# A change to a kernel

A Trainium2 kernel in raw Bass. Each change is traced through the code before it is run; then its result is given, and at the end why.

## The inputs

From the reference program:

~~~python
kernel_name = 'mk_decoder_preln_d2_seqx_r4_c4dda0'
~~~

The reference program's inputs, by name, type and shape:

~~~text
x: float32 [16, 100, 256]
ctx_1024: float32 [16, 361, 256]
mask_BxS2_ik1: int32 [16, 361]
L0_attn_ln1_g: float32 [256]
L0_attn_ln1_b: float32 [256]
L0_attn_Wq: float32 [256, 1024]
L0_attn_bq: float32 [1024]
L0_attn_Wk: float32 [256, 1024]
L0_attn_bk: float32 [1024]
L0_attn_Wv: float32 [256, 1024]
L0_attn_bv: float32 [1024]
L0_attn_Wg: float32 [256, 1024]
L0_attn_bg: float32 [1024]
L0_attn_decay_logit: float32 [16]
L0_attn_Wo: float32 [1024, 256]
L0_attn_bo: float32 [256]
L0_attn_ln2_g: float32 [256]
L0_attn_ln2_b: float32 [256]
L0_attn_W1: float32 [256, 1024]
L0_attn_b1: float32 [1024]
L0_attn_W2: float32 [1024, 256]
L0_attn_b2: float32 [256]
L0_xattn_Wq: float32 [256, 16, 64]
L0_xattn_bq: float32 [16, 64]
L0_xattn_Wk: float32 [256, 16, 64]
L0_xattn_bk: float32 [16, 64]
L0_xattn_Wv: float32 [256, 16, 64]
L0_xattn_bv: float32 [16, 64]
L0_xattn_Wo: float32 [16, 64, 256]
L0_xattn_bo: float32 [256]
L0_ffn_weight: float32 [256, 256]
L0_ffn_bias: float32 [256]
L0_ffn_delta_w: float32 [256, 8]
L0_ffn_delta_act: float32 [1]
L1_attn_W_attn: float32 [768, 256]
L1_attn_b_attn: float32 [768]
L1_attn_W_proj: float32 [256, 256]
L1_attn_b_proj: float32 [256]
L1_attn_rel_emb: float32 [32, 16]
L1_xattn_Wq: float32 [256, 256]
L1_xattn_Wk: float32 [256, 256]
L1_xattn_Wv: float32 [256, 256]
L1_ffn_w_gate: float32 [768, 256]
L1_ffn_w_up: float32 [768, 256]
L1_ffn_w_down: float32 [256, 768]
~~~

## The kernel

This version passes the check below. Parts that the changes do not touch are left out, as marked.

~~~python
from contextlib import ExitStack, contextmanager
import numpy as np
import concourse.bass as bass
from concourse import mybir
ALU = mybir.AluOpType
ACT = mybir.ActivationFunctionType
F32 = mybir.dt.float32
I32 = mybir.dt.int32
I16 = mybir.dt.int16
U16 = mybir.dt.uint16
F32R = mybir.dt.float32r
AX_X = mybir.AxisListType.X
AXES_XY = mybir.AxisListType.XY
ds = bass.ds
B, T, D = 16, 100, 256
S = 361
P = 128
KD = D // P
H, DH = 16, 64
C = H * DH
KC = C // P
DH1 = D // H
G = 4
NG = B // G
N = G * T
# ... lines 26 to 30 left out
SP = S + S % 2
EPS = 1e-5
ROUND = 12582912.0
EXPONENT = 0x7F800000
BUCKETS, MAX_DISTANCE = 32, 128
LINE = 2 * T - 1
MASKED = -1e30
# ... lines 38 to 44 stand in the diff
    _n += _rows
NV = _n
def chained(*parts):
    for part in parts:
        yield from part
def vec_col(vec, name, c):
    return vec[:, COL[name] + c:COL[name] + c + 1]
class Chain:
    def __init__(self, engine, sem):
        self.engine, self.sem, self.base, self.n = engine, sem, 0, 0
    def link(self, instruction):
        instruction.then_inc(self.sem, 1)
        self.n += 1
        self.engine.wait_ge(self.sem, self.base + self.n)
    @contextmanager
    def rounds(self, i, count, per, first=0):
        before = self.base + self.n
        self.base, self.n = i * per + (before - first * per), 0
        yield
        assert self.n == per, f"a round links {self.n} ops, not {per}"
        self.base, self.n = before + count * per, 0
def decoder_kernel(nc, a, out):
    with ExitStack() as ctx:
        def sem(name):
            return ctx.enter_context(nc.semaphore(name))
        def sb(name, shape, dt=F32, scope=ctx):
            return scope.enter_context(nc.sbuf_tensor(name, shape, dt))
        bank = [ctx.enter_context(nc.psum_tensor(f"bank{k}", [P, 512], F32)) for k in range(8)]
        ident = sb("ident", [P, P])
        ones = sb("ones", [1, P])
        eps = sb("eps", [P, 1])
# ... lines 76 to 81 left out
        zT = sb("zT", [P, KD, B * T])
        vec = sb("vec", [P, NV])
# ... lines 84 to 87 left out
        stats_all = sb("stats_all", [T, B, 6])
# ... lines 89 to 101 left out
        delta2 = sb("delta2", [P, KD * 8 + 1])
# ... lines 103 to 114 stand in the diff
        with ExitStack() as s:
# ... lines 116 to 164 left out
                rel = sb("rel", [BUCKETS + 1, H], scope=s2)
# ... lines 166 to 202 left out
            fscale = sb("fscale", [T, G * 8], scope=s)
# ... lines 204 to 209 left out
        xc = sb("xc", [P, G, NS, D], scope=ahead)
        mask_i = sb("mask_i", [T, G, S], I32, scope=ahead)
        with ExitStack() as s:
            relb = sb("relb", [T, 4, 4, T], scope=s)
# ... lines 214 to 229 stand in the diff
            mask_n = sb("mask_n", [T, G, S], scope=s)
# ... lines 231 to 267 left out
        scratch = nc.dram_tensor("line_scratch", [H, LINE], F32, kind="Internal").ap()
        parked = nc.dram_tensor("parked_weights", [9, P, 512], F32, kind="Internal").ap()
        vec_in, small_in, bias_in = sem("vec_in"), sem("small_in"), sem("bias_in")
# ... lines 271 to 275 left out
        line_in, relb_in = sem("line_in"), sem("relb_in")
        dve_link, act_link, pool_link = sem("dve_link"), sem("act_link"), sem("pool_link")
# ... lines 278 to 288 left out
        ln_z, ln_t, ln_done = sem("ln_z"), sem("ln_t"), sem("ln_done")
# ... lines 290 to 293 left out
        xa_s, xa_max, xa_exp, xa_r, xa_p = sem("xa_s"), sem("xa_max"), sem("xa_exp"), sem("xa_r"), sem("xa_p")
# ... lines 295 to 305 stand in the diff
        x1_t, x1_ca, x1_cd, x1_q, x1_qc, x1_s, x1_m = (sem("x1_t"), sem("x1_ca"), sem("x1_cd"), sem("x1_q"), sem("x1_qc"),
# ... lines 307 to 315 left out
        VEC_DMAS = len(VECTORS) + 2
# ... lines 317 to 323 stand in the diff
                jobs.append((kind, what, blocks, raw, count, need))
            for k in range(KD):
                add("qk", k, [raw6[:, m, k * P:(k + 1) * P] for m in range(4)], raw6_in, 16)
# ... lines 327 to 341 left out
        JOBS = side_jobs()
        PARK_JOBS = [j for j, job in enumerate(JOBS) if job[0] == "park"]
        JOBS_AT = {(0, 2): (0, 1), (0, 3): (2, 3), (0, 4): (4,), (0, 6): (5, 6)}
        for _g in range(1, NG):
# ... lines 346 to 353 stand in the diff
        def in_slots(engine, slot, rounds=None):
# ... lines 355 to 362 left out
        HALF = N // 2
        PARTS = B * T // HALF
        GATE, UP, PRODUCT, OUTPUT = 1, 2, 3, 4
# ... lines 366 to 371 left out
        TURN = {0: 4, 1: NG + 5, 2: 2 * NG + 6, 3: 2 * NG + 7, 4: 2 * NG + 8}
# ... lines 373 to 383 left out
        def in_pairs(engine, slot, rounds=None):
# ... lines 385 to 396 left out
        def _(sp):
            def load_rows(g):
                sp.dma_start(x[:, G * g:G * g + G, :], a["x"][G * g:G * g + G].rearrange("b t d -> t b d")).then_inc(x_in[min(g, 1)], 16)
            def load_half(name, dst, half, count):
                cols = slice(512 * half, 512 * half + 512)
# ... lines 402 to 415 left out
            load_raw("L1_attn_W_attn", raw6[:], raw6_in)
# ... lines 417 to 428 stand in the diff
            sp.wait_ge(prep_t, 4)
            load_raw("L0_ffn_weight", raw2[:], raw2_in)
            sp.wait_ge(prep_c, 5)
            sp.dma_start(scratch, line[:]).then_inc(line_in, 16)
# ... lines 433 to 457 left out
# ... lines 458 to 464 stand in the diff
                    sp.dma_start(w[:, k, 0:512], parked[3 * n + k]).then_inc(park_in, 16)
# ... lines 466 to 477 stand in the diff
                    src, m = src.rearrange("a s d -> (a s) d"), m.rearrange("a s -> (a s)")
                for k, (k0, n) in enumerate(KS):
                    sp.dma_start(xc[0:n, r, k, :], src[k0:k0 + n, :]).then_inc(xc_in[r], 16)
                sp.dma_start(mask_i[:, r, :], m.partition_broadcast(T)).then_inc(xc_in[r], 16)
            for r in range(G):
                load_1(r, r)
            with sp.Fori(0, NG - 1) as g:
# ... lines 485 to 491 left out
# ... lines 492 to 499 stand in the diff
            def split(high, low, whole, done):
# ... lines 501 to 504 left out
                nc.gpsimd.tensor_tensor(low, whole, high.bitcast(F32), ALU.subtract).then_inc(done, 1)
# ... lines 506 to 542 left out
            for n, part in enumerate((cxTh[:, :, :, S:], cxTl[:, :, :, S:])):
                nc.gpsimd.memset(part.bitcast(F32), 0.0).then_inc(xa_zero, 1)
# ... lines 545 to 548 left out
            nc.gpsimd.tensor_tensor(oTl[:], bv, oTh[:].bitcast(F32), ALU.subtract).then_inc(xa_bv, 1)
# ... lines 550 to 558 stand in the diff
                nc.gpsimd.tensor_copy(high[:], w[:]).then_inc(f1_w, 1)
                pool.wait_ge(f1_w, 2 * n + 1)
                nc.gpsimd.tensor_tensor(low[:], w[:], high[:].bitcast(F32), ALU.subtract).then_inc(f1_w, 1)
# ... lines 562 to 564 left out
            nc.gpsimd.tensor_tensor(dnl[:], wdown[:], dnh[:].bitcast(F32), ALU.subtract).then_inc(f1_w, 1)
        @block.tensor
        def _(pe):
# ... lines 568 to 593 left out
            def side_job(j):
                kind, what, blocks, raw, count, need = JOBS[j]
# ... lines 596 to 600 left out
                if j > 1:
# ... lines 602 to 608 stand in the diff
# ... lines 609 to 617 left out
            def project(n, kinds):
                c = n % KC
                cols = slice(c * P, (c + 1) * P)
# ... lines 621 to 862 left out
            with pe.Fori(0, NG) as g:
# ... lines 864 to 866 left out
                pe.wait_ge(ff_x, g + 1)
                for t in range(G):
# ... lines 869 to 871 left out
# ... lines 872 to 979 stand in the diff
# ... lines 980 to 1086 left out
        def _(act):
            def deviation(turn):
                act.wait_ge(var_ready, turn)
                nc.scalar.activation(std, moments[:, :, 1], ACT.Sqrt, bias=eps[0:T, :]).then_inc(std_ready, 1)
            def column(name, c):
                return vec[:, COL[name] + c:COL[name] + c + 1]
            def all_deviations(turn):
                act.wait_ge(var_ready, turn)
                nc.scalar.activation(std_all[:], moments_all[:, :, 1], ACT.Sqrt, bias=eps[0:T, :]).then_inc(std_ready, 1)
            act.dma_start(ident[:], a["identity"]).then_inc(vec_in, 16)
# ... lines 1097 to 1103 stand in the diff
                          a["L0_ffn_delta_w"].rearrange("(k p) n -> p k n", p=P)).then_inc(small_in, 16)
            act.dma_start(delta[:, KD * 8:], a["L0_ffn_delta_act"].partition_broadcast(P)).then_inc(small_in, 16)
            act.dma_start(onehot[:], a["bucket_onehot"]).then_inc(small_in, 16)
            act.dma_start(rel[0:BUCKETS, :], a["L1_attn_rel_emb"]).then_inc(small_in, 16)
# ... lines 1108 to 1137 left out
            def keys_gates(n):
# ... lines 1139 to 1144 left out
                nc.scalar.activation(gate0[:, n % 2, :], bank[G_BANK0][:, 0:N], ACT.Sigmoid,
                                     bias=column("L0_attn_bg", c)).then_inc(l0_ga, 1)
            def sums_out(g, summed, name):
# ... lines 1148 to 1151 left out
                for m in range(KD):
                    act.wait_ge(summed, KD * KC * g + KD * (KC - 1) + m + 1)
                    nc.scalar.activation(full[:, m, :], bank[SUM_BANK0 + m][:, 0:N], ACT.Identity,
                                         bias=column(name, m)).then_inc(l0_sc, 1)
            def job_out(j):
                kind, what = JOBS[j][0:2]
# ... lines 1158 to 1166 stand in the diff
                    ins = nc.scalar.copy(parking[:, what, 0:512], src[:, 0:512])
# ... lines 1168 to 1170 left out
            def weights_high(landed, count, high, w, cols):
                act.wait_ge(landed, count)
                nc.scalar.copy(high[:, :, cols], w[:, :, cols]).then_inc(l0_wh, 1)
            first_deviations(1, 0, 1)
            weights_high(wa_in[0], 16, wk0h, wk0, slice(0, 512))
            weights_high(wa_in[1], 16, wg0h, wg0, slice(0, 512))
# ... lines 1177 to 1183 stand in the diff
                    keys_gates(0)
                    weights_high(wo_in, 16, wo0h, wo0, slice(0, D))
# ... lines 1186 to 1303 left out
            with act.Fori(0, NG) as g:
                deviation(TURN[1] + g + 1)
                for k in range(KD):
# ... lines 1307 to 1359 stand in the diff
                there, c, o = step(2)
                if there:
# ... lines 1362 to 1364 left out
                    nc.scalar.copy(pxT[0:n, o, 2, :], bank[5][0:n, 2 * T:3 * T]).then_inc(x1_pc, 1)
# ... lines 1366 to 1438 left out
        def _(dve):
# ... lines 1440 to 1462 left out
            def all_rows(turn, src=None):
                if src is None:
                    link(nc.vector.memset(pause[:, 3:4], 0.0))
                else:
                    for b in range(B):
                        ins = nc.vector.bn_stats(stats_all[:, b, :], src[:, b, :])
                    link(ins)
                for b in range(B):
                    ins = nc.vector.bn_aggr(moments_all[:, b, :], stats_all[:, b, :])
                ins.then_inc(var_ready, 1)
                dve.wait_ge(std_ready, turn)
                link(nc.vector.reciprocal(rstd_all[:], std_all[:]))
            def all_normalized(group):
                for b in range(G * group, G * group + G):
                    ins = nc.vector.tensor_scalar(z[:, b, :], x[:, b, :], moments_all[:, b, 0:1], rstd_all[:, b:b + 1],
                                                  ALU.subtract, ALU.mult)
# ... lines 1479 to 1486 stand in the diff
# ... lines 1487 to 1602 left out
            for g in range(NG):
# ... lines 1604 to 1611 left out
                for c in range(2, KC):
# ... lines 1613 to 1617 left out
                    if g == 0:
# ... lines 1619 to 1624 left out
                        if c == 4:
                            second_variances(3, 1, NG)
                            weights_low(6, w2l, w2, w2h, slice(0, D))
# ... lines 1628 to 1633 stand in the diff
# ... lines 1634 to 1637 left out
                for m in range(KD):
                    dve.wait_ge(l0_st, KD * 2 * g + m + 1)
                    part = zg[:, :, m * P:(m + 1) * P]
# ... lines 1641 to 1662 left out
                else:
# ... lines 1664 to 1670 stand in the diff
                return nc.vector.scalar_tensor_tensor(dst, src, bias, high.bitcast(F32), ALU.add, ALU.subtract)
            def added(b):
                dve.wait_ge(xa_wo, b + 2)
                row = x[:, ds(b, 1), :].rearrange("p a d -> p (a d)")
                link(nc.vector.tensor_tensor(row, bank[7][0:T, 0:D], row, ALU.add))
                nc.vector.tensor_tensor(row, row, bo1[:], ALU.add).then_inc(xa_x, 1)
# ... lines 1677 to 1752 left out
            def products_added(g):
                for t in range(G):
                    dve.wait_ge(ff_mm, G * g + t + 1)
                    row = row_of(x, g, t)
                    link(nc.vector.tensor_tensor(row, bank[4 + t][0:T, 0:D], row, ALU.add))
                    ins = nc.vector.tensor_tensor(row, row, bffn[:], ALU.add)
                ins.then_inc(ff_x, 1)
            dve.sem_inc(ff_x, 1)
            quantized(0)
            with dve.Fori(1, NG) as g, chain.rounds(g, NG - 1, 2 + 1 + 11 + G, 1):
                dve.wait_ge(ff_t, KD * g)
                quantized(g)
# ... lines 1765 to 1837 stand in the diff
                there, c, o = step(1)
                if there:
                    dve.wait_ge(x1_mask, c + 1)
                    dve.wait_ge(x1_s, c + 1)
                    nc.vector.tensor_tensor(sx[:, o, :], bank[4][0:T, 0:S], mask_f[:, o, :], ALU.mult).then_inc(x1_r, 1)
                    dve.wait_ge(x1_r, c + 1)
                    link(nc.vector.tensor_tensor(sx[:, o, :], sx[:, o, :], mask_n[:, o, :], ALU.add))
                    nc.vector.tensor_reduce(nmx2[:, o:o + 1], sx[:, o, :], AX_X, ALU.max, negate=True).then_inc(x1_m, 1)
# ... lines 1846 to 2023 left out
~~~

## The check

Each version is built for the chip and then run in the instruction-level simulator with its race detector on. The run must end, and the outputs must be finite and agree with the reference within bounds. A version can fail by a data race, a semaphore race, a deadlock, NaN or inf, wrong values, a read of memory that it has not written, or a refusal by the build. The simulator fills memory that was never written with NaN and refuses most reads of bytes that still belong to an earlier tile.

## Change 1, to the kernel above

~~~diff
--- before.py
+++ after.py
@@ -38,7 +38,7 @@
 MASK_FILL = -99999.0
 VECTORS = [("L0_attn_ln1_g", 2), ("L0_attn_ln1_b", 2), ("L0_attn_bq", 8), ("L0_attn_bk", 8), ("L0_attn_bv", 8),
            ("L0_attn_bg", 8), ("L0_attn_ln2_g", 2), ("L0_attn_ln2_b", 2), ("L0_attn_b1", 8),
-           ("L0_attn_bo", 2), ("L0_attn_b2", 2), ("L0_xattn_bq", 8), ("L0_xattn_bk", 8), ("L0_xattn_bv", 8)]
+           ("L0_attn_bo", 2), ("L0_attn_b2", 2), ("L0_xattn_bq", 8), ("L0_xattn_bk", 8), ("L0_xattn_bv", 8), ("L1_attn_b_attn", 4)]
 COL, _n = {}, 0
 for _name, _rows in VECTORS:
     COL[_name] = _n
@@ -103,12 +103,13 @@
         late = ExitStack()
         bo1 = sb("bo1", [T, D], scope=late)
         bffn = sb("bffn", [T, D], scope=late)
-        wq1 = sb("wq1", [P, KD, 4 * P], scope=late)
-        wk1 = sb("wk1", [P, KD, 4 * P], scope=late)
+        wq1 = sb("wq1", [P, KD, D], scope=late)
+        wk1 = sb("wk1", [P, KD, D], scope=late)
         wv1 = sb("wv1", [P, KD, D], scope=late)
         wproj = sb("wproj", [P, KD, D], scope=late)
-        bq1 = sb("bq1", [P, 4], scope=late)
-        bk1 = sb("bk1", [P, 4], scope=late)
+        bq1 = sb("bq1", [P, KD], scope=late)
+        bk1 = sb("bk1", [P, KD, 2], scope=late)
+        parity = sb("parity", [P, 2], scope=late)
         wqk = sb("wqk", [P, KD, D], scope=late)
         wvx = sb("wvx", [P, KD, D], scope=late)
         wffn = sb("wffn", [P, KD, D], scope=late)
@@ -214,16 +215,15 @@
             bproj = sb("bproj", [T, D], scope=s)
             bv1 = sb("bv1", [T, D], scope=s)
             mirror = sb("mirror", [T, T], scope=s)
-            zTb = sb("zTb", [P, KD, 2 * T], scope=s)
-            q1T = sb("q1T", [P, 4, 2 * T], scope=s)
-            k1z = sb("k1z", [P, 4, 4, 2 * T], scope=s)
-            v1 = sb("v1", [T, 2, H, DH1 + 1], scope=s)
-            s1 = sb("s1", [T, 2, H, T], scope=s)
-            p1T = sb("p1T", [T, 2, H, T], scope=s)
-            mx1 = sb("mx1", [T, 2, H], scope=s)
-            rs1 = sb("rs1", [T, 2, H], scope=s)
-            y1 = sb("y1", [T, 2, D], scope=s)
-            y1T = sb("y1T", [P, 2, KD, T], scope=s)
+            q1T = sb("q1T", [P, 2, KD, 2 * T], scope=s)
+            k1z = sb("k1z", [P, 2, KD, 2, 2, T], scope=s)
+            v1z = sb("v1z", [T, 2, 8, 2, 2 * DH1], scope=s)
+            ones1 = sb("ones1", [T, 2, 2 * DH1], scope=s)
+            s1 = sb("s1", [T, 2, 4, 4 * T], scope=s)
+            p1T = sb("p1T", [T, 2, 4, 4 * T], scope=s)
+            mx1 = sb("mx1", [T, 2, 4, 4], scope=s)
+            rs1 = sb("rs1", [P, 2, KD * T], scope=s)
+            y1T = sb("y1T", [P, 2, KD * T], scope=s)
         with ExitStack() as s:
             xcT = sb("xcT", [P, G, KD, S], scope=s)
             mask_f = sb("mask_f", [T, G, S], scope=s)
@@ -295,11 +295,10 @@
         xa_t, xa_pT, xa_av, xa_oh, xa_ol = sem("xa_t"), sem("xa_pT"), sem("xa_av"), sem("xa_oh"), sem("xa_ol")
         xa_wo, xa_x = sem("xa_wo"), sem("xa_x")
         ff_q, ff_t, ff_c, ff_mm, ff_x = sem("ff_q"), sem("ff_t"), sem("ff_c"), sem("ff_mm"), sem("ff_x")
-        a1_zb, a1_qk, a1_sb, a1_s, a1_sum, a1_max = (sem("a1_zb"), sem("a1_qk"), sem("a1_sb"), sem("a1_s"), sem("a1_sum"),
-                                                     sem("a1_max"))
-        a1_exp, a1_t, a1_ca, a1_cd, a1_av = sem("a1_exp"), sem("a1_t"), sem("a1_ca"), sem("a1_cd"), sem("a1_av")
-        a1_v, a1_vm, a1_rb, a1_kb = sem("a1_v"), sem("a1_vm"), sem("a1_rb"), sem("a1_kb")
-        a1_y, a1_yt, a1_yc, a1_pr, a1_x, a1_ones = sem("a1_y"), sem("a1_yt"), sem("a1_yc"), sem("a1_pr"), sem("a1_x"), sem("a1_ones")
+        a1_rb, a1_sb, a1_ones, a1_bias, a1_rows = sem("a1_rb"), sem("a1_sb"), sem("a1_ones"), sem("a1_bias"), sem("a1_rows")
+        a1_qk, a1_kb, a1_qb, a1_vm, a1_v = sem("a1_qk"), sem("a1_kb"), sem("a1_qb"), sem("a1_vm"), sem("a1_v")
+        a1_s, a1_sum, a1_max, a1_sub, a1_exp = sem("a1_s"), sem("a1_sum"), sem("a1_max"), sem("a1_sub"), sem("a1_exp")
+        a1_t, a1_ca, a1_av, a1_y, a1_pr, a1_x = sem("a1_t"), sem("a1_ca"), sem("a1_av"), sem("a1_y"), sem("a1_pr"), sem("a1_x")
         xc_in = [sem(f"xc_in{r}") for r in range(G)]
         x1_mask = sem("x1_mask")
         x1_r = sem("x1_r")
@@ -317,7 +316,8 @@
         SMALL_DMAS = 4
         STEPS = NG * KC
         K_BANK0, G_BANK0, V_BANK0, Q_BANK0, SUM_BANK0, SIDE_BANK0 = 0, 1, 2, 3, 4, 6
-        BIAS_DMAS = 2 + 8
+        BIAS_DMAS = 2
+        RELB_DMAS = 3 + 8
         def side_jobs():
             jobs = []
             def add(kind, what, blocks, raw=None, count=0, need=0):
@@ -346,8 +346,8 @@
             for _c in range(3):
                 JOBS_AT[_g, 4 + _c] = (PARK_JOBS[3 * (_g - 1) + _c],)
         JOBS_AT[NG - 1, 3] = (PARK_JOBS[6] - 1,)
-        PAIRS, SETS = B // 2, range(8)
-        SB, TB = [0, 1, 2, 3, 4, 7, 0, 1], [4, 7, 2, 3, 4, 7, 2, 3]
+        PAIRS = B // 2
+        TB, Y_BANK, QK_BANK = (4, 5), 6, 7
         def steps(g, r):
             first, over = isinstance(g, int) and g == 0, isinstance(g, int) and g == NG
             return lambda lag: (not (first and r < lag) and not (over and r >= lag), G * g + (r - lag), (r - lag) % G)
@@ -417,12 +417,6 @@
             load_raw("L1_attn_W_proj", raw2[:], raw2_in)
             for name, dst in (("L0_xattn_bo", bo1), ("L0_ffn_bias", bffn)):
                 sp.dma_start(dst[:], a[name].partition_broadcast(T)).then_inc(bias_in, 16)
-            battn = a["L1_attn_b_attn"]
-            sp.wait_ge(memsets, 4)
-            for k, dst in enumerate((bq1, bk1)):
-                for j in range(4):
-                    src = battn[k * D:(k + 1) * D].rearrange("(c j d) -> j d c", j=4, d=DH1)[j]
-                    sp.dma_start(dst[32 * j:32 * j + DH1, :], src, allow_slow_non_contiguous=True).then_inc(bias_in, 16)
             sp.wait_ge(prep_t, 3)
             for n, name in enumerate(("L1_xattn_Wq", "L1_xattn_Wk", "L1_xattn_Wv")):
                 load_raw(name, raw6[:, 2 * n:2 * n + 2, :], raw6_in)
@@ -458,7 +452,14 @@
             with sp.Fori(1, B) as b:
                 sp.wait_ge(xa_ct, KD * b)
                 load_ctx(ds(b, 1))
-            sp.wait_ge(ff_x, NG + 1)
+            sp.wait_ge(xa_x, B + 1)
+            sp.dma_start(mirror[:], a["mirror"]).then_inc(relb_in, 16)
+            for j in range(4):
+                for c in range(2):
+                    src = bass.AP(tensor=scratch.tensor, offset=(8 * c + 2 * j) * LINE, ap=[[1, T], [LINE, 2], [1, T]])
+                    sp.dma_start(relb[:, j, 2 * c:2 * c + 2, :], src).then_inc(relb_in, 16)
+            sp.dma_start(bproj[:], a["L1_attn_b_proj"].partition_broadcast(T)).then_inc(relb_in, 16)
+            sp.dma_start(bv1[:], a["L1_attn_b_attn"][2 * D:3 * D].partition_broadcast(T)).then_inc(relb_in, 16)
             sp.wait_ge(park_out, 16 * 9)
             for n, w in enumerate((wup, wgate)):
                 for k in range(KD):
@@ -466,12 +467,6 @@
                 sp.dma_start(w[:, :, 512:], parked[3 * n + 2].rearrange("p (k n) -> p k n", k=KD)).then_inc(park_in, 16)
             for i in range(3):
                 sp.dma_start(wdown[:, 2 * i:2 * i + 2, :], parked[6 + i].rearrange("p (k n) -> p k n", k=2)).then_inc(park_in, 16)
-            sp.dma_start(bproj[:], a["L1_attn_b_proj"].partition_broadcast(T)).then_inc(relb_in, 16)
-            sp.dma_start(bv1[:], battn[2 * D:3 * D].partition_broadcast(T)).then_inc(relb_in, 16)
-            sp.dma_start(mirror[:], a["mirror"]).then_inc(relb_in, 16)
-            for j in range(4):
-                src = bass.AP(tensor=scratch.tensor, offset=j * LINE, ap=[[1, T], [4 * LINE, 4], [1, T]])
-                sp.dma_start(relb[:, j], src).then_inc(relb_in, 16)
             def load_1(b, r):
                 src, m = a["ctx_1024"][b], a["mask_BxS2_ik1"][b]
                 if len(src.shape) == 3:
@@ -492,8 +487,7 @@
             sp.wait_ge(out_done, 16 * PARTS)
         @block.gpsimd
         def _(pool):
-            for n, (tile, value) in enumerate(((ones[:], 1.0), (eps[:], EPS), (bq1[:], 0.0), (bk1[:], 0.0),
-                                               (rel[BUCKETS:BUCKETS + 1, :], 1.0), (wq1[:], 0.0), (wk1[:], 0.0))):
+            for n, (tile, value) in enumerate(((ones[:], 1.0), (eps[:], EPS), (rel[BUCKETS:BUCKETS + 1, :], 1.0))):
                 nc.gpsimd.memset(tile, value).then_inc(memsets, 1)
                 pool.wait_ge(memsets, n + 1)
             links = 0
@@ -550,9 +544,21 @@
             pool.wait_ge(xa_wh, 3)
             nc.gpsimd.tensor_tensor(wxol[:], wxo[:], wxoh[:].bitcast(F32), ALU.subtract).then_inc(xa_bv, 1)
             pool.wait_ge(ff_x, NG + 1)
-            nc.gpsimd.memset(v1[:], 1.0).then_inc(a1_ones, 1)
-            pool.wait_ge(a1_ones, 1)
-            nc.gpsimd.memset(k1z[:], 0.0).then_inc(a1_ones, 1)
+            for n, (part, value) in enumerate(((v1z[:], 0.0), (ones1[:, 0, 0:DH1], 1.0), (ones1[:, 1, DH1:], 1.0),
+                                               (ones1[:, 0, DH1:], 0.0), (ones1[:, 1, 0:DH1], 0.0))):
+                nc.gpsimd.memset(part, value).then_inc(a1_ones, 1)
+                pool.wait_ge(a1_ones, n + 1)
+            pool.wait_ge(relb_in, 16 * RELB_DMAS)
+            for g in range(NG):
+                pool.wait_ge(ln_z, NG + g + 1)
+                rows_g = x[:, G * g:G * g + G, :]
+                nc.gpsimd.tensor_tensor(rows_g, rows_g, bproj[:].unsqueeze(1).broadcast_to([T, G, D]), ALU.add).then_inc(a1_rows, 1)
+            for b in range(B):
+                for j in range(4):
+                    pool.wait_ge(a1_max, 4 * b + j + 1)
+                    heads = s1[:, b % 2, j, :].rearrange("q (h k) -> q h k", h=4)
+                    nc.gpsimd.tensor_tensor(heads, heads, mx1[:, b % 2, j, :].unsqueeze(2).broadcast_to([T, 4, T]),
+                                            ALU.subtract).then_inc(a1_sub, 1)
             pool.wait_ge(a1_x, B + 1)
             pool.wait_ge(park_in, 16 * 9)
             for n, (high, low, w) in enumerate(((wgh, wgl, wgate), (wuh, wul, wup))):
@@ -602,7 +608,7 @@
                     pe.wait_ge(prep_c, j - 1)
                 if kind == "line":
                     pe.wait_ge(small_in, 16 * SMALL_DMAS)
-                    pe.wait_ge(memsets, 7)
+                    pe.wait_ge(memsets, 3)
                     mm = pe.matmul(o[0:H, 0:LINE], rel[:], onehot[:], start=True, stop=True)
                 elif kind == "product":
                     for m in range(KD):
@@ -872,108 +878,110 @@
                     mm.then_inc(ff_mm, 1)
             pe.wait_ge(ff_x, NG + 1)
             all_transposes(2)
-            pe.wait_ge(relb_in, 112)
-            pe.wait_ge(bias_in, 16 * BIAS_DMAS)
-            pe.wait_ge(a1_ones, 2)
+            pe.wait_ge(relb_in, 16 * RELB_DMAS)
             for j in range(4):
-                mm = pe.matmul(bank[j][0:T, 0:4 * T], mirror[:], relb[:, j].rearrange("q c k -> q (c k)"), start=True, stop=True)
+                mm = pe.matmul(bank[j][0:T, 0:4 * T], mirror[:], relb[:, j].rearrange("q h k -> q (h k)"), start=True, stop=True)
             mm.then_inc(a1_rb, 1)
-            pe.wait_ge(a1_sb, 1)
-            def queries_keys(i, r):
-                w = (wk1, wq1)[r // 2]
-                for m in range(2):
-                    c = 2 * (r % 2) + m
+            def keys_projected(i):
+                if i:
+                    pe.wait_ge(a1_qb, i)
+                for c in range(KD):
                     for k in range(KD):
-                        mm = pe.matmul(bank[r][:, m * 2 * T:(m + 1) * 2 * T], w[:, k, c * P:(c + 1) * P],
-                                       zT[:, k, ds(2 * T * i, 2 * T)], start=(k == 0), stop=(k == KD - 1))
-                        if m < 1 or k < KD - 1:
-                            yield
+                        mm = pe.matmul(bank[QK_BANK][:, 2 * T * c:2 * T * (c + 1)], wk1[:, k, c * P:(c + 1) * P],
+                                       zT[:, k, 2 * T * i:2 * T * (i + 1)], start=(k == 0), stop=(k == KD - 1))
                 mm.then_inc(a1_qk, 1)
-                yield
-            def values(i):
-                pe.wait_ge(a1_zb, i + 1)
-                for p in range(2):
+            def queries_projected(i):
+                pe.wait_ge(a1_kb, i + 1)
+                for c in range(KD):
                     for k in range(KD):
-                        mm = pe.matmul(bank[5][0:T, p * D:(p + 1) * D], zTb[:, k, p * T:(p + 1) * T], wv1[:, k, :],
-                                       start=(k == 0), stop=(k == KD - 1))
-                        if p < 1 or k < KD - 1:
-                            yield
+                        mm = pe.matmul(bank[QK_BANK][:, 2 * T * c:2 * T * (c + 1)], wq1[:, k, c * P:(c + 1) * P],
+                                       zT[:, k, 2 * T * i:2 * T * (i + 1)], start=(k == 0), stop=(k == KD - 1))
+                mm.then_inc(a1_qk, 1)
+            def values_projected(b):
+                if b == 1:
+                    pe.wait_ge(a1_v, 1)
+                if b > 1:
+                    pe.wait_ge(a1_ca, 4 * (b - 2) + 4)
+                for k in range(KD):
+                    mm = pe.matmul(bank[TB[1]][0:T, 0:D], zT[:, k, T * b:T * (b + 1)], wv1[:, k, :],
+                                   start=(k == 0), stop=(k == KD - 1))
                 mm.then_inc(a1_vm, 1)
-                yield
-            def weighted_values(p, between, every):
-                for j in range(4):
-                    for c in range(4):
-                        h = 4 * c + j
-                        mm = pe.matmul(bank[TB[p]][0:T, h * 17:(h + 1) * 17], p1T[:, p, 4 * j + c, :], v1[:, p, h, :],
-                                       start=True, stop=True)
-                        if j == 3 and c == 3:
-                            mm.then_inc(a1_av, 1)
-                        if (4 * j + c) % every == every - 1:
-                            next(between, None)
-            def outputs(i):
-                pe.wait_ge(a1_y, 2 * i + 2)
-                for p in range(2):
-                    for k in range(KD):
-                        mm = pe.transpose(bank[5][:, (2 * p + k) * T:(2 * p + k + 1) * T], y1[:, p, k * P:(k + 1) * P],
-                                          ident[0:T, 0:T])
-                mm.then_inc(a1_yt, 1)
-                pe.wait_ge(a1_yc, i + 1)
-                pe.wait_ge(a1_x, 2 * i + 1)
-                for p in range(2):
-                    for k in range(KD):
-                        mm = pe.matmul(bank[6][0:T, p * D:(p + 1) * D], y1T[:, p, k, :], wproj[:, k, :],
-                                       start=(k == 0), stop=(k == KD - 1))
+            def head_scores(b):
+                i, p = divmod(b, 2)
+                pe.wait_ge(a1_kb, i + 1)
+                pe.wait_ge(a1_qb, i + 1)
+                if b:
+                    pe.wait_ge(a1_sum, 4 * b)
+                else:
+                    pe.wait_ge(a1_sb, 1)
+                for c in range(KD):
+                    for j in range(4):
+                        rows_j = slice(32 * j, 32 * j + 32)
+                        mm = pe.matmul(bank[j][0:T, 2 * T * c:2 * T * (c + 1)], q1T[rows_j, i % 2, c, T * p:T * (p + 1)],
+                                       k1z[rows_j, i % 2, c, p].rearrange("r e k -> r (e k)"), start=True, stop=True)
+                mm.then_inc(a1_s, 1)
+            def heads_transposed(b, j):
+                pe.wait_ge(a1_exp, 4 * b + j + 1)
+                if j > 1:
+                    pe.wait_ge(a1_ca, 4 * b + j - 1)
+                elif j == 1:
+                    if b + 1 < B:
+                        pe.wait_ge(a1_v, b + 2)
+                    else:
+                        pe.wait_ge(a1_ca, 4 * b)
+                elif b > 1:
+                    pe.wait_ge(a1_x, b - 1)
+                for h in range(4):
+                    cols = slice(T * h, T * (h + 1))
+                    mm = pe.transpose(bank[TB[j % 2]][0:T, cols], s1[:, b % 2, j, cols], ident[0:T, 0:T])
+                mm.then_inc(a1_t, 1)
+            def heads_weighted(b):
+                pe.wait_ge(a1_ca, 4 * b + 4)
+                pe.wait_ge(a1_v, b + 1)
+                pe.wait_ge(a1_ones, 5)
+                if b:
+                    pe.wait_ge(a1_y, b)
+                for part in range(2):
+                    for c in range(KD):
+                        for e in range(2):
+                            for j in range(4):
+                                left = ones1[:, e, :] if part else v1z[:, b % 2, 4 * c + j, e, :]
+                                cols = slice(KD * T * part + T * c, KD * T * part + T * (c + 1))
+                                mm = pe.matmul(bank[Y_BANK][32 * j:32 * j + 32, cols], left,
+                                               p1T[:, b % 2, j, T * (2 * c + e):T * (2 * c + e + 1)], start=(e == 0), stop=(e == 1))
+                mm.then_inc(a1_av, 1)
+            def heads_output(b):
+                pe.wait_ge(a1_y, b + 1)
+                if b + 1 < B:
+                    pe.wait_ge(a1_ca, 4 * (b + 1) + 3)
+                for c in range(KD):
+                    mm = pe.matmul(bank[TB[0]][0:T, 0:D], y1T[:, b % 2, T * c:T * (c + 1)], wproj[:, c, :],
+                                   start=(c == 0), stop=(c == KD - 1))
                 mm.then_inc(a1_pr, 1)
-            def two_batches(i, first, last):
-                pe.wait_ge(a1_sb, 2 * i + 3)
-                pe.wait_ge(a1_kb, 2 * i + 2)
-                for n in SETS:
-                    p, j = divmod(n, 4)
-                    if n == 4 and not first:
-                        pe.wait_ge(a1_y, 2 * i)
-                    if n >= 6:
-                        pe.wait_ge(a1_sum, 8 * i + n - 5)
-                    for c in range(4):
-                        mm = pe.matmul(bank[SB[n]][0:T, c * T:(c + 1) * T], q1T[:, c, p * T:(p + 1) * T],
-                                       k1z[:, j, c, p * T:(p + 1) * T], start=True, stop=True)
-                    mm.then_inc(a1_s, 1)
-                if not first:
-                    pe.wait_ge(a1_v, i + 1)
-                    outputs(i - 1)
-                for n in SETS:
-                    p, j = divmod(n, 4)
-                    if n == 4 and not last:
-                        for r in range(2):
-                            pe.wait_ge(a1_sum, 8 * i + 7 + r)
-                            for _ in queries_keys(i + 1, r):
-                                pass
-                    pe.wait_ge(a1_exp, 8 * i + n + 1)
-                    if n < 2:
-                        pe.wait_ge(a1_sum, 8 * i + n + 5)
-                    if n >= 4:
-                        pe.wait_ge((a1_ca, a1_cd)[n % 2], 4 * i + (n - 4) // 2 + 1)
-                    for c in range(4):
-                        mm = pe.transpose(bank[TB[n]][0:T, c * T:(c + 1) * T], s1[:, p, 4 * j + c, :], ident[0:T, 0:T])
-                    mm.then_inc(a1_t, 1)
-                pe.wait_ge(a1_ca, 4 * i + 3)
-                pe.wait_ge(a1_cd, 4 * i + 2)
-                if first:
-                    pe.wait_ge(a1_v, i + 1)
-                weighted_values(0, iter(()) if last else values(i + 1), 4)
-                pe.wait_ge(a1_ca, 4 * i + 4)
-                pe.wait_ge(a1_cd, 4 * i + 4)
-                weighted_values(1, iter(()) if last else chained(queries_keys(i + 1, 2), queries_keys(i + 1, 3)), 2)
-            for r in range(4):
-                for _ in queries_keys(0, r):
-                    pass
-            for _ in values(0):
-                pass
-            two_batches(0, True, False)
-            with pe.Fori(1, PAIRS - 1) as i:
-                two_batches(i, False, False)
-            two_batches(PAIRS - 1, False, True)
-            outputs(PAIRS - 1)
-            pe.wait_ge(a1_x, B + 1)
+            keys_projected(0)
+            queries_projected(0)
+            values_projected(0)
+            head_scores(0)
+            keys_projected(1)
+            values_projected(1)
+            for b in range(B):
+                if b + 1 < B:
+                    head_scores(b + 1)
+                heads_transposed(b, 0)
+                heads_transposed(b, 1)
+                if b % 2 and b + 3 < B:
+                    keys_projected((b + 3) // 2)
+                if b % 2 == 0 and b + 2 < B:
+                    queries_projected(b // 2 + 1)
+                heads_transposed(b, 2)
+                heads_transposed(b, 3)
+                if b:
+                    heads_output(b - 1)
+                heads_weighted(b)
+                if b + 2 < B:
+                    values_projected(b + 2)
+            heads_output(B - 1)
+            pe.wait_ge(a1_x, B)
             all_transposes(3)
             def pe_slot(g, r):
                 step = steps(g, r)
@@ -1097,7 +1105,7 @@
             for name, n in VECTORS:
                 r = COL[name]
                 src = (a[name].rearrange("(c h) d -> c (h d)", h=2) if name.startswith("L0_xattn")
-                       else a[name].rearrange("(c p) -> c p", p=P))
+                       else a[name][0:n * P].rearrange("(c p) -> c p", p=P))
                 act.dma_start(rows[r:r + n, :], src).then_inc(vec_in, 16)
             act.dma_start(logits[:], a["L0_attn_decay_logit"].rearrange("(c h) -> c h", h=2)).then_inc(vec_in, 16)
             act.dma_start(delta[:, 0:KD * 8].rearrange("p (k n) -> p k n", k=KD),
@@ -1158,9 +1166,8 @@
                 src = bank[SIDE_BANK0 + j % 2]
                 act.wait_ge(prep_t, j + 1)
                 if kind == "qk":
-                    heads = lambda w: w[:, what, :].rearrange("p (h e) -> p h e", e=32)[:, :, 0:DH1]
-                    nc.scalar.mul(heads(wq1), src[:, 0:D].rearrange("p (h d) -> p h d", d=DH1), DH1 ** -0.5)
-                    ins = nc.scalar.copy(heads(wk1), src[:, D:2 * D].rearrange("p (h d) -> p h d", d=DH1))
+                    nc.scalar.mul(wq1[:, what, :], src[:, 0:D], DH1 ** -0.5)
+                    ins = nc.scalar.copy(wk1[:, what, :], src[:, D:2 * D])
                 elif kind == "line":
                     ins = nc.scalar.copy(line[:], src[0:H, 0:LINE])
                 elif kind == "park":
@@ -1177,7 +1184,6 @@
             rows_high0(0)
             weights_high(wa_in[2], 16, wv0h, wv0, slice(0, 512))
             weights_high(wa_in[3], 16, wq0h, wq0, slice(0, 512))
-            act.wait_ge(memsets, 7)
             for g in range(NG):
                 first, follows = KC * g, g + 1 < NG
                 if g == 0:
@@ -1307,53 +1313,53 @@
                     act.wait_ge(ff_t, KD * g + k + 1)
                     nc.scalar.copy(fqT[:, k, :], bank[k][:, 0:N]).then_inc(ff_c, 1)
             all_copies(2, TURN[2])
-            act.wait_ge(bias_in, 16 * BIAS_DMAS)
-            nc.scalar.mul(bq1[:], bq1[:], DH1 ** -0.5).then_inc(act_link, 1)
-            act.wait_ge(act_link, 3)
             act.wait_ge(a1_rb, 1)
             for j in range(4):
-                ins = nc.scalar.copy(relb[:, j].rearrange("q c k -> q (c k)"), bank[j][0:T, 0:4 * T])
+                ins = nc.scalar.copy(relb[:, j].rearrange("q h k -> q (h k)"), bank[j][0:T, 0:4 * T])
             ins.then_inc(a1_sb, 1)
-            def queries_out(i, r):
-                act.wait_ge(a1_qk, 4 * i + r + 3)
-                for m in range(2):
-                    c = 2 * r + m
-                    ins = nc.scalar.activation(q1T[:, c, :], bank[2 + r][:, m * 2 * T:(m + 1) * 2 * T], ACT.Identity,
+            def keys_masked(i):
+                act.wait_ge(a1_bias, 1)
+                act.wait_ge(a1_qk, 2 * i + 1)
+                if i > 1:
+                    act.wait_ge(a1_s, 2 * i - 2)
+                for c in range(KD):
+                    src = bank[QK_BANK][:, 2 * T * c:2 * T * (c + 1)].rearrange("d (p k) -> d p k", p=2)
+                    for e in range(2):
+                        ins = nc.scalar.activation(k1z[:, i % 2, c, :, e, :], src, ACT.Identity, scale=parity[:, e:e + 1],
+                                                   bias=bk1[:, c, e:e + 1])
+                ins.then_inc(a1_kb, 1)
+            def queries_out(i):
+                act.wait_ge(a1_qk, 2 * i + 2)
+                if i > 1:
+                    act.wait_ge(a1_s, 2 * i - 2)
+                for c in range(KD):
+                    ins = nc.scalar.activation(q1T[:, i % 2, c, :], bank[QK_BANK][:, 2 * T * c:2 * T * (c + 1)], ACT.Identity,
                                                bias=bq1[:, c:c + 1])
-                ins.then_inc(a1_sb, 1)
-            def features(i):
-                nc.scalar.copy(zTb[:], zT[:, :, ds(2 * T * i, 2 * T)]).then_inc(a1_zb, 1)
-            def outputs_copied(i):
-                act.wait_ge(a1_yt, i + 1)
-                nc.scalar.copy(y1T[:].rearrange("p b k q -> p (b k q)"), bank[5][:, 0:2 * KD * T]).then_inc(a1_yc, 1)
-            def act_two_batches(i, first, last):
-                for n in SETS:
-                    p, j = divmod(n, 4)
-                    act.wait_ge(a1_max, 8 * i + n + 1)
-                    for h in range(4 * j, 4 * j + 4):
-                        ins = nc.scalar.activation(s1[:, p, h, :], s1[:, p, h, :], ACT.Exp, bias=mx1[:, p, h:h + 1])
-                    ins.then_inc(a1_exp, 1)
-                    if n == 1 and not last:
-                        act.wait_ge(a1_vm, i + 1)
-                        features(i + 1)
-                    if n == 2 and not first:
-                        outputs_copied(i - 1)
-                for n in SETS[::2]:
-                    p, j = divmod(n, 4)
-                    act.wait_ge(a1_t, 8 * i + n + 1)
-                    nc.scalar.copy(p1T[:, p, 4 * j:4 * j + 4, :], bank[TB[n]][0:T, 0:4 * T]
-                                   .rearrange("k (c q) -> k c q", c=4)).then_inc(a1_ca, 1)
-                if not last:
-                    for r in range(2):
-                        queries_out(i + 1, r)
-            for r in range(2):
-                queries_out(0, r)
-            features(0)
-            act_two_batches(0, True, False)
-            with act.Fori(1, PAIRS - 1) as i:
-                act_two_batches(i, False, False)
-            act_two_batches(PAIRS - 1, False, True)
-            outputs_copied(PAIRS - 1)
+                ins.then_inc(a1_qb, 1)
+            def head_exponents(b):
+                for j in range(4):
+                    act.wait_ge(a1_sub, 4 * b + j + 1)
+                    nc.scalar.activation(s1[:, b % 2, j, :], s1[:, b % 2, j, :], ACT.Exp).then_inc(a1_exp, 1)
+            def heads_copied(b, j):
+                act.wait_ge(a1_t, 4 * b + j + 1)
+                if b > 1:
+                    act.wait_ge(a1_av, b - 1)
+                nc.scalar.copy(p1T[:, b % 2, j, :], bank[TB[j % 2]][0:T, 0:4 * T]).then_inc(a1_ca, 1)
+            keys_masked(0)
+            queries_out(0)
+            keys_masked(1)
+            head_exponents(0)
+            for b in range(B):
+                heads_copied(b, 0)
+                heads_copied(b, 1)
+                if b % 2 and b + 3 < B:
+                    keys_masked((b + 3) // 2)
+                if b % 2 == 0 and b + 2 < B:
+                    queries_out(b // 2 + 1)
+                heads_copied(b, 2)
+                heads_copied(b, 3)
+                if b + 1 < B:
+                    head_exponents(b + 1)
             all_copies(3, TURN[3])
             def act_slot(g, r):
                 step = steps(g, r)
@@ -1479,8 +1485,8 @@
                 return ins
             def row_of(tensor, g, t):
                 return tensor[:, ds(G * g + t, 1), :].rearrange("p a d -> p (a d)")
-            def norm(n):
-                all_rows(TURN[n], x)
+            def norm(n, src=None):
+                all_rows(TURN[n], src)
                 for g in range(NG):
                     all_normalized(g).then_inc(ln_z, 1)
             def blocks(ap):
@@ -1628,6 +1634,15 @@
                             both_deviations(3, 1, NG)
                         if c == 5:
                             rows_once_normalized(0)
+                        if c == 6:
+                            for e in range(2):
+                                ins = nc.vector.tensor_reduce(parity[:, e:e + 1], ident[:].rearrange(
+                                    "p (n e d) -> p n e d", e=2, d=DH1)[:, :, e, :], AXES_XY, ALU.max)
+                            link(ins)
+                            col = COL["L1_attn_b_attn"]
+                            nc.vector.tensor_scalar(bq1[:], vec[:, col:col + KD], DH1 ** -0.5, None, ALU.mult)
+                            nc.vector.tensor_tensor(bk1[:], vec[:, col + KD:col + 2 * KD].unsqueeze(2).broadcast_to([P, KD, 2]),
+                                                    parity[:].unsqueeze(1).broadcast_to([P, KD, 2]), ALU.mult).then_inc(a1_bias, 1)
                     if g == 2 and c == 3:
                         ffn_weight_rounded(g)
                     if c == KC - 2 and follows:
@@ -1664,7 +1679,7 @@
                     sums_added(g)
             dve.wait_ge(l0_x, NG)
             dve.wait_ge(bias_in, 16 * BIAS_DMAS)
-            norm(1)
+            norm(1, x)
             def rest(dst, src, high, bias=None):
                 if bias is None:
                     return nc.vector.tensor_tensor(dst, src, high.bitcast(F32), ALU.subtract)
@@ -1765,73 +1780,68 @@
                 products_added(g - 1)
             products_added(NG - 1)
             dve.wait_ge(ff_x, NG + 1)
-            norm(2)
-            dve.wait_ge(relb_in, 112)
-            dve.wait_ge(a1_ones, 2)
-            dve.wait_ge(act_link, 3)
-            heads = lambda ap: ap.rearrange("p (h d) -> p h d", d=DH1)
-            def values_out(i):
-                dve.wait_ge(a1_vm, i + 1)
-                for p in range(2):
-                    ins = nc.vector.tensor_tensor(v1[:, p, :, 0:DH1], heads(bank[5][0:T, p * D:(p + 1) * D]), heads(bv1[:]),
-                                                  ALU.add)
+            norm(2, x)
+            dve.wait_ge(relb_in, 16 * RELB_DMAS)
+            dve.wait_ge(a1_ones, 1)
+            def values_out(b):
+                dve.wait_ge(a1_vm, b + 1)
+                if b > 1:
+                    dve.wait_ge(a1_av, b - 1)
+                for e in range(2):
+                    heads = lambda ap: ap.rearrange("k (n e d) -> k n e d", e=2, d=DH1)[:, :, e, :]
+                    ins = nc.vector.tensor_tensor(v1z[:, b % 2, :, e, DH1 * e:DH1 * (e + 1)], heads(bank[TB[1]][0:T, 0:D]),
+                                                  heads(bv1[:]), ALU.add)
                 ins.then_inc(a1_v, 1)
-            def outputs_added(i):
-                dve.wait_ge(a1_pr, i + 1)
-                for p in range(2):
-                    row = x[:, ds(2 * i + p, 1), :].rearrange("p a d -> p (a d)")
-                    link(nc.vector.tensor_tensor(row, bank[6][0:T, p * D:(p + 1) * D], row, ALU.add))
-                    nc.vector.tensor_tensor(row, row, bproj[:], ALU.add).then_inc(a1_x, 1)
-            def keys_out(i, r):
-                dve.wait_ge(a1_qk, 4 * i + r + 1)
-                for j in range(4):
-                    h = slice(32 * j, 32 * j + 32)
-                    ins = nc.vector.tensor_tensor(k1z[h, j, 2 * r:2 * r + 2, :], bank[r][h, 0:4 * T]
-                                                  .rearrange("p (m q) -> p m q", m=2),
-                                                  bk1[h, 2 * r:2 * r + 2].unsqueeze(2).broadcast_to([32, 2, 2 * T]), ALU.add)
-                ins.then_inc(a1_kb, 1)
-            def dve_two_batches(i, first, last):
-                for n in range(len(SETS) + 1):
-                    if n < len(SETS):
-                        p, j = divmod(n, 4)
-                        dve.wait_ge(a1_s, 8 * i + n + 1)
-                        nc.vector.tensor_tensor(s1[:, p, 4 * j:4 * j + 4, :], bank[SB[n]][0:T, 0:4 * T]
-                                                .rearrange("q (c k) -> q c k", c=4), relb[:, j], ALU.add).then_inc(a1_sum, 1)
-                    if n:
-                        p, j = divmod(n - 1, 4)
-                        dve.wait_ge(a1_sum, 8 * i + n)
-                        nc.vector.tensor_reduce(mx1[:, p, 4 * j:4 * j + 4], s1[:, p, 4 * j:4 * j + 4, :], AX_X, ALU.max,
-                                                negate=True).then_inc(a1_max, 1)
-                for n in SETS[1::2]:
-                    p, j = divmod(n, 4)
-                    if n == 5:
-                        if not last:
-                            keys_out(i + 1, 0)
-                            keys_out(i + 1, 1)
-                        if not first:
-                            outputs_added(i - 1)
-                    dve.wait_ge(a1_t, 8 * i + n + 1)
-                    nc.vector.tensor_copy(p1T[:, p, 4 * j:4 * j + 4, :], bank[TB[n]][0:T, 0:4 * T]
-                                          .rearrange("k (c q) -> k c q", c=4)).then_inc(a1_cd, 1)
-                for p in range(2):
-                    dve.wait_ge(a1_av, 2 * i + p + 1)
-                    av = bank[TB[p]][0:T, 0:H * (DH1 + 1)].rearrange("q (h e) -> q h e", h=H)
-                    link(nc.vector.reciprocal(rs1[:, p], av[:, :, DH1]))
-                    nc.vector.tensor_tensor(heads(y1[:, p]), av[:, :, 0:DH1], rs1[:, p].unsqueeze(2).broadcast_to([T, H, DH1]),
-                                            ALU.mult).then_inc(a1_y, 1)
-                if not last:
-                    values_out(i + 1)
-            dve.sem_inc(a1_x, 1)
-            dve.wait_ge(a1_sb, 1)
-            keys_out(0, 0)
-            keys_out(0, 1)
+            def biased(b, j):
+                if b > 1:
+                    dve.wait_ge(a1_t, 4 * (b - 2) + j + 1)
+                nc.vector.tensor_tensor(s1[:, b % 2, j, :], bank[j][0:T, 0:4 * T], relb[:, j].rearrange("q h k -> q (h k)"),
+                                        ALU.add).then_inc(a1_sum, 1)
+            def highest(b, j):
+                dve.wait_ge(a1_sum, 4 * b + j + 1)
+                nc.vector.tensor_reduce(mx1[:, b % 2, j, :], s1[:, b % 2, j, :].rearrange("q (h k) -> q h k", h=4), AX_X,
+                                        ALU.max).then_inc(a1_max, 1)
+            def scores_out(b):
+                if b == 0:
+                    dve.wait_ge(a1_sb, 1)
+                dve.wait_ge(a1_s, b + 1)
+                biased(b, 0)
+                biased(b, 1)
+                highest(b, 0)
+                biased(b, 2)
+                highest(b, 1)
+                biased(b, 3)
+                highest(b, 2)
+                highest(b, 3)
+            def heads_scaled(b):
+                dve.wait_ge(a1_av, b + 1)
+                link(nc.vector.reciprocal(rs1[:, b % 2, :], bank[Y_BANK][:, KD * T:2 * KD * T]))
+                if b > 1:
+                    dve.wait_ge(a1_pr, b - 1)
+                nc.vector.tensor_tensor(y1T[:, b % 2, :], bank[Y_BANK][:, 0:KD * T], rs1[:, b % 2, :], ALU.mult).then_inc(a1_y, 1)
+            def outputs_added(b):
+                dve.wait_ge(a1_pr, b + 1)
+                dve.wait_ge(a1_rows, b // G + 1)
+                nc.vector.tensor_tensor(x[:, b, :], bank[TB[0]][0:T, 0:D], x[:, b, :], ALU.add).then_inc(a1_x, 1)
+            def row_stats_1(b):
+                dve.wait_ge(a1_x, b + 1)
+                return nc.vector.bn_stats(stats_all[:, b, :], x[:, b, :])
             values_out(0)
-            dve_two_batches(0, True, False)
-            with dve.Fori(1, PAIRS - 1) as i, chain.rounds(i, PAIRS - 2, 4, 1):
-                dve_two_batches(i, False, False)
-            dve_two_batches(PAIRS - 1, False, True)
-            outputs_added(PAIRS - 1)
-            dve.wait_ge(a1_x, B + 1)
+            scores_out(0)
+            for b in range(B):
+                if b:
+                    heads_scaled(b - 1)
+                if b + 1 < B:
+                    values_out(b + 1)
+                    scores_out(b + 1)
+                if b > 1:
+                    row_stats_1(b - 2)
+                if b:
+                    outputs_added(b - 1)
+            heads_scaled(B - 1)
+            row_stats_1(B - 2)
+            outputs_added(B - 1)
+            row_stats_1(B - 1)
             norm(3)
             def dve_slot(g, r):
                 step = steps(g, r)
~~~

### Trace

1. The hunks, in order.
- `VECTORS` gains `("L1_attn_b_attn", 4)`: four more rows and columns of `vec`.
- Late tiles: `wq1`, `wk1` become [P, KD, D]; `bq1`, `bk1` are reshaped; `parity` is new.
- Scope `s`: new `q1T`, `k1z`, `v1z`, `ones1`, `s1`, `p1T`, `mx1`, `rs1`, `y1T`; `zTb`, `v1`, `y1` go.
- Semaphores `a1_*`: `a1_zb`, `a1_cd`, `a1_yt`, `a1_yc` go; `a1_bias`, `a1_rows`, `a1_qb`, `a1_sub` are new. `BIAS_DMAS` = 2, `RELB_DMAS` = 11. `TB` = (4, 5), `Y_BANK` 6, `QK_BANK` 7.
- SP: `bq1`/`bk1` loads go; the `relb` loads move ahead, behind `xa_x`.
- Pool: three start memsets; new memsets, row additions and max subtractions.
- PE: `memsets` 3; the layer-1 attention is rewritten, unrolled over 16 batches.
- ACT: bias source slice, weight copies, attention part rewritten, `memsets` 7 wait removed.
- DVE: `parity`, `bq1`, `bk1` computed; `norm(n, src)`; attention rewritten; `dve.sem_inc(a1_x, 1)` removed.

2. Vector rows: the old counts sum to 76, now 80, within 128 partitions. `a[name][0:n * P]` takes 512 of the 768 elements of the attention bias, and whole vectors elsewhere (256 or 1024). `VEC_DMAS = len(VECTORS) + 2` follows: identity, 15 vectors, logits make 17. Closed.

3. Space: old layer-1 tiles in scope `s` include `k1z` at 12800 B; the new one is 2·2·2·2·100·4 = 6400 B. `v1z` is 4096 B against 2176, `rs1` 1600 against 128. The total falls, and `wq1`, `wk1` halve. Semaphores: 21 `a1_*` before, 21 after. Closed.

4. Memsets: `ones`, `eps`, `rel` make 3, matching `pe.wait_ge(memsets, 3)`. The removed zeroing of `wq1`/`wk1` matters only if padding is read; the new copies fill all of `[:, what, :]` for both `what` values. `bq1` and `bk1` are now fully written by DVE, and ACT waits `a1_bias` 1 in `keys_masked(0)` before using either. `parity` reduces `ident` viewed as n=8, e=2, d=16, which is 128 columns. Closed.

5. Relative bias: mirror 1 + 8 + `bproj` + `bv1` = 11 DMAs, matching `16 * RELB_DMAS`. Heads are 8c+2j+e, the same as rows 32j of chunk c with parity e. Does the earlier load, after `xa_x` instead of `ff_x`, overwrite a live feed-forward tile at the same address? `fscale` stands in an earlier scope; the allocations between are partly left out, so the addresses cannot be formed. This remains a possible race only.

6. PE banks. `head_scores` writes bank j from row tile j: four row tiles, four different banks, as the Trainium skill's PSUM page asks of row tiles. `heads_weighted` writes bank 6 in quadrants 32j; for one quadrant and column range, e=0 starts and e=1 adds, and matmuls in between go to other quadrants. The PSUM page's zero region is bank × quadrants written, so no partial sum is lost. Closed.

7. Loop counts. Start: `a1_qk` is 1 keys(0), 2 queries(0), 3 keys(1). At b=0, `queries_projected(1)` waits `a1_kb` 2, given by `keys_masked(1)`, which ACT issues before `heads_copied(0, 0)`. At b=1, `keys_projected(2)` waits `a1_qb` 2, from `queries_out(1)`. Bank 7 alternates cleanly.
Middle, b=6: `head_scores(7)` waits `a1_sum` 28, from `scores_out(6)` in DVE's trip 5. `heads_transposed(6, 0)` waits `a1_x` 5, from `outputs_added(4)` in DVE's trip 5, whose `heads_output(4)` PE issued in its trip 5. `heads_transposed(6, 1)` waits `a1_v` 8, from `values_out(7)` in DVE's trip 6, which needs `a1_av` 6. `heads_output(5)` waits `a1_y` 6 and `a1_ca` 27; both come. 
Last, b=15: `heads_transposed(15, 1)` takes the `else`, `a1_ca` 60. `heads_weighted(15)` waits `a1_y` 15. Then `heads_output(15)` waits `a1_y` 16, from `heads_scaled(B - 1)`. The attention itself completes.

8. Reuse of `s1` and `mx1`: `biased(b, j)` waits `a1_t` of batch b−2, which implies exponent and subtraction of that batch. `p1T` waits `a1_av` b−1; `k1z` and `q1T` wait `a1_s` 2i−2. Pool's row additions follow `ln_z`, and `outputs_added` waits `a1_rows` b // 4 + 1. The base `NG` in `ln_z` comes from `norm(1, x)`, if no left-out line adds to it. `norm(3)` takes statistics from `row_stats_1`, which covers b = 0 to 15, each after `a1_x` b+1. Closed apart from that base.

9. Now `a1_x` as a total. The removed `dve.sem_inc(a1_x, 1)` gave 1, and the old `outputs_added` gave 2 for each of 8 pairs: 17 in all. That met the old `pe.wait_ge(a1_x, B + 1)` and Pool's `pool.wait_ge(a1_x, B + 1)`. The new code has one increment, in `outputs_added(b)`: `.then_inc(a1_x, 1)`, called for b = 0 to 14 in the loop and once for 15. The total is 16. The PE wait became `pe.wait_ge(a1_x, B)`, and DVE waits b+1 ≤ 16. Did Pool's wait change too? In the Pool hunk, `pool.wait_ge(a1_x, B + 1)` is an unmarked context line right after the new subtraction loop. It still asks for 17.

10. Could an unseen line supply the 17th? The old printed increments already gave the exact 17, and the unseen lines are unchanged; nothing printed points to another increment. So Pool, after 64 subtractions, stays at 17 > 16 for ever. Behind that wait come the splits `nc.gpsimd.tensor_copy(high[:], w[:]).then_inc(f1_w, 1)`, so the last feed-forward's weights never get their high and low parts. Even with every other engine done, Pool's stream cannot end.

11. Weighing: the hang holds on every schedule. The early `relb` load of step 5 could race sooner, but only if its addresses overlap feed-forward tiles, which the printed lines do not show. Nothing suggests a build refusal. Forecast: layer-1 attention runs through, then Pool waits on `a1_x` for a value that never comes, and the run stops in deadlock.

Verdict before the run: it deadlocks (chance of passing: 3 in 100).

### Result

The version failed with a data race.

~~~text
RaceCondition: Single-core race (core 0)
WRITE(xc) without proper synchronization with prior op READ(fscale) which is DVE instruction #1580, but this WRITE is only synchronized with DVE instructions through #1560. The current op is SDMA packets on HWDGE queue of SP (qSPDynamicHW) engines 0,1,2,3,4,5,6,7,8,9,10,11,12,13,14,15 (#108 on engine 0).
Prior Instruction I-11323 : DVE Reciprocal wait:S[dve_link]>=119 out=[dt.float32@finv_set:[[32, 100], [1, 32]]] in=[dt.float32@fscale_set:[[32, 100], [1, 32]]]  update:S[dve_link]++1
Current Instruction I-161 :  SP DMACopy out=[dt.float32@xc_set:[[3072, 128], [1, 256]]] in=[dt.float32@in_ctx_1024_dram_set:[[256, 128], [1, 256]]] queue=qSPDynamicHW mode=Copy oob_is_err=True cce_op=AluOpType.bypass single_packet=False ant_dge_precooked=True  update:S[xc_in0]+=16
~~~

## Trying a fix

SP's first context DMA writes xc while DVE's Reciprocal, instruction #1580, may still read fscale; that write is ordered only after DVE #1560. The two tiles evidently share bytes. In SP's stream the change replaced `sp.wait_ge(ff_x, NG + 1)` by `sp.wait_ge(xa_x, B + 1)`. That suits the relb loads it moved ahead, but load_1 follows and was guarded by the old wait too. The repair must restore ff_x before xc, yet may leave the relb loads early. One slip and one possible slip stand beside it. Pool asks a1_x for 17 while outputs_added gives 16 (steps 9 and 10). PE's `pe.wait_ge(a1_sb, 1)` moved behind `keys_projected(0)`, so no printed wait orders its zT read after ACT's all_copies(2); whether all_transposes waits is not printed, so that race is only likely.

~~~diff
--- before.py
+++ after.py
@@ -461,4 +461,5 @@
             sp.dma_start(bproj[:], a["L1_attn_b_proj"].partition_broadcast(T)).then_inc(relb_in, 16)
             sp.dma_start(bv1[:], a["L1_attn_b_attn"][2 * D:3 * D].partition_broadcast(T)).then_inc(relb_in, 16)
+            sp.wait_ge(ff_x, NG + 1)
             sp.wait_ge(park_out, 16 * 9)
             for n, w in enumerate((wup, wgate)):
@@ -560,5 +561,5 @@
                     nc.gpsimd.tensor_tensor(heads, heads, mx1[:, b % 2, j, :].unsqueeze(2).broadcast_to([T, 4, T]),
                                             ALU.subtract).then_inc(a1_sub, 1)
-            pool.wait_ge(a1_x, B + 1)
+            pool.wait_ge(a1_x, B)
             pool.wait_ge(park_in, 16 * 9)
             for n, (high, low, w) in enumerate(((wgh, wgl, wgate), (wuh, wul, wup))):
@@ -959,4 +960,5 @@
                                    start=(c == 0), stop=(c == KD - 1))
                 mm.then_inc(a1_pr, 1)
+            pe.wait_ge(a1_sb, 1)
             keys_projected(0)
             queries_projected(0)
~~~

ff_x reaches NG + 1 only after the last feed-forward rows, so xc then follows every read of fscale. The feed-forward needs none of SP's later loads, a1_sb needs no projection, and a1_x reaches exactly B, so the waits can all be met. No space changes. The main risk is the early loads of relb, mirror, bproj and bv1, whose bytes may belong to a feed-forward tile. The ln_z base of Pool's row additions holds only if no left-out line adds to it. Chance of passing: 66 in 100.

The patched version passed the check.

The run confirms that the race and the hang are gone; the patched version was not run on a chip. `sp.wait_ge(ff_x, NG + 1)` cures the race, and it also holds back the parked reloads until the feed-forward has ended, as the version before the change did. Just before `for r in range(G)` it would still order `xc`; whether the parked reloads could safely run ahead of it rests on left-out lines. The `a1_sb` hunk guessed at left-out lines. Its need is unproven.

## Why change 1 failed

A DMA into reused bytes needs a wait that covers their last reader on another engine. The rule comes from the message and the code; that the two tiles share bytes is taken from the message. Before the change, `sp.wait_ge(ff_x, NG + 1)` protected the context loads, since SP issues in order. The Trainium skill's overview page says engines synchronize only through semaphores, so a chip could overwrite `fscale` before the read; whether its timing does so was not run.

For the hang, the rule is arithmetic: a wait for at least a count ends only if the increments reach it.

The trace in hindsight. Step 5 went wrong. It named the exchange of `ff_x` for `xa_x`, but asked only whether the earlier load of `relb` overwrites a live tile. It did not follow SP's stream to `load_1(r, r)`, printed as context. The old wait had stood before those loads too. The printed scopes, `fscale` in `s` and `xc` in `ahead` after it, showed that reuse was possible, and the other printed SP waits gave no order with the feed-forward.

Steps 9 and 10 hold: 16 increments cannot meet `pool.wait_ge(a1_x, B + 1)`, and the patched version asks for `B`. That wait comes after all of the layer-1 attention, later than the first context loads, so step 11 ranked the two faults wrongly. The failing run shows the race alone; the hang by itself was not run.

Step 4 misstates the view of `ident`: 128 columns with e=2 and d=16 give n=4, not n=8, which would be 256 columns. The view is still legal.

To carry over. When a wait on an in-order queue is weakened or moved, list every later access issued on that queue up to the next equivalent wait, and check each against what other engines may still read or write in the same bytes, tiles of closed scopes included.
